# A change to a kernel

A Trainium2 kernel in raw Bass. Each change is traced through the code before it is run; then its result is given, and at the end why.

## The inputs

From the reference program:

~~~python
kernel_name = 'mk_cond_resid_d2_seqx_r8_5a005d'
~~~

The reference program's inputs, by name, type and shape:

~~~text
x: float32 [16, 128, 256]
cond_2048: float32 [16, 256]
L0_cond_W_ih: float32 [256, 768]
L0_cond_W_hh: float32 [256, 768]
L0_cond_b_ih: float32 [768]
L0_cond_b_hh: float32 [768]
L1_cond_ada_w: float32 [256, 1536]
L1_cond_ada_b: float32 [1536]
L1_cond_qkv_w: float32 [256, 6144]
L1_cond_qkv_b: float32 [6144]
L1_cond_out_w: float32 [2048, 256]
L1_cond_out_b: float32 [256]
L1_cond_ffn_w1: float32 [256, 1024]
L1_cond_ffn_b1: float32 [1024]
L1_cond_ffn_w2: float32 [1024, 256]
L1_cond_ffn_b2: float32 [256]
~~~

## The kernel

This version passes the check below. Parts that the changes do not touch are left out, as marked.

~~~python
import concourse.bass as bass
from concourse import mybir
from contextlib import ExitStack
import math
P = 128
B, T, D = 16, 128, 256
KD = D // P
GATES = 3 * D
GM = GATES // P
H, DH = 16, 128
INNER = H * DH
MLP = 4 * D
FM = MLP // P
ADA = 6 * D // P
QUAD = 4
NG = B // QUAD
N = QUAD * T
BS = 8
NBL = T // BS
GB = KD * B
assert BS * B == P
EPS = 1e-6
SCALE = DH ** -0.5
WCOLS = (3 * INNER * KD + H * D + KD * MLP + FM * D)
PB = 4
PC = WCOLS // (NBL * PB)
assert PC * PB * NBL == WCOLS
GK = 32 + 2 * GM
QKV_PIECES = -(-3 * INNER * KD // PC)
HEADS = NG * H
AHEAD = (0, 6, 8, 14)
NA = len(AHEAD)
ITEMS = [(e, n, 1, 0, B, 4, 2 * P) for n in range(NBL - 2) for e in range(NA)]
LAST_ITEMS = {"old": (0, NBL - 2, 1, 0, B, 2, 0), "new": (0, NBL - 1, 1, 0, QUAD, 3, 0), 1: (1, NBL - 2, 2, 0, B, 5, 0),
              "rest": (0, NBL - 1, 1, QUAD, B, 4, 0), 2: (2, NBL - 2, 2, 0, B, 4, 0), 3: (3, NBL - 2, 2, 0, B, 4, 0)}
LAST = {what: len(ITEMS) + i for i, what in enumerate(LAST_ITEMS)}
ITEMS += LAST_ITEMS.values()
WHOLE = [d for d in range(HEADS) if d % H not in AHEAD]
SLOTS = [(which, head) for head in AHEAD for which in range(2)]
SLOTS += [(which, head) for which in range(3) for head in range(H) if (which, head) not in SLOTS]
AHEAD_PIECES = -(-2 * NA * KD * DH // PC)
LAG = 3
TILES = NG * FM
HALF = N // 2
ROWS_AT, BACK_AT = 13, 17
FORWARD, BACK, HIGH = {4: 0, 6: 1}, {11: 0, 12: 1}, {12: 0, 14: 1}
ROW_TILES = {3: (0, 0), 4: (0, 1), 5: (1, 0), 6: (1, 1)}
STATS, CENTRE, MODULATE = {6: 0, 8: 1}, {10: 0, 11: 1}, {12: 0, 14: 1}
VAR = 9
LATER = {4: "rest", 6: 2, 9: 3}
REST_AT, SUM_AT, LOW_AT = 5, 11, 15
AHEAD_PLACE = {0: 0, 2: 1, 4: 2, 6: 3}
SUMS = {4: slice(0, 5), 7: slice(5, BS)}
MOD_FROM = 3
BI, BH, BA, BQ = 0, GM, 2 * GM, 2 * GM + ADA
BV = BQ + 2 * H
BO = BQ + 3 * H
B1 = BO + KD
B2 = B1 + FM
NB = B2 + KD
SH1, SC1, G1, SH2, SC2, G2 = (i * KD for i in range(6))
def build(nc, x, cols_in, cond_rows, gate_rows, W_ih, W_hh, ada_a, ada_r, ada_b, weights, out):
    f32, f16 = mybir.dt.float32, mybir.dt.float16
    ALU, ACT, AX = mybir.AluOpType, mybir.ActivationFunctionType, mybir.AxisListType
    ctx = ExitStack()
    with ctx:
        def sb(name, shape, dt=f32, scope=ctx):
            return scope.enter_context(nc.sbuf_tensor(name, shape, dt))
        def sem(name):
            return ctx.enter_context(nc.semaphore(name))
        ident = sb("ident", [P, P])
        w_hi = sb("w_hi", [P, WCOLS], f16)
        w_lo = sb("w_lo", [P, WCOLS], f16)
# ... lines 74 to 118 left out
        xr2 = sb("xr2", [P, KD, B, T])
        st6 = sb("st6", [P, QUAD, 6])
        part = sb("part", [P, 3, QUAD])
        mean = sb("mean", [P, QUAD])
        msq = sb("msq", [P, QUAD])
        mvar = sb("mvar", [P, QUAD])
        rstd = sb("rstd", [P, QUAD])
        veps = sb("veps", [P, QUAD])
        nat0 = sb("nat0", [P, QUAD, D])
        xn = sb("xn", [P, QUAD, D])
        v_hi = sb("v_hi", [P, 3, N], f16)
        v_lo = sb("v_lo", [P, 3, N], f16)
        pT_hi = sb("pT_hi", [P, QUAD, T], f16)
        pT_lo = sb("pT_lo", [P, QUAD, T], f16)
        aT_hi = sb("aT_hi", [P, 2, N], f16)
        aT_lo = sb("aT_lo", [P, 2, N], f16)
        prob = sb("prob", [P, QUAD, T])
        p_hi = sb("p_hi", [P, N], f16)
        p_lo = sb("p_lo", [P, N], f16)
        mx = sb("mx", [P, QUAD])
        nmx = sb("nmx", [P, QUAD])
        den = sb("den", [P, QUAD])
        rden = sb("rden", [P, QUAD])
        four = sb("four", [P, 4, N], f16)
        bank = [ctx.enter_context(nc.psum_tensor(f"bank{i}", [P, 512], f32)) for i in range(8)]
        wih32, whh32, adaw, adar = (xr[:, :, a:b, :].rearrange("p k n c -> p k (n c)")
                                    for a, b in ((0, 6), (6, 12), (12, 16), (8, 16)))
        yf = xn[:, :, :].rearrange("p j (k t) -> p j k t", k=KD)
        gated = xn[:, :, :].rearrange("p j d -> p (j d)").rearrange("p (k j t) -> p k j t", k=KD, j=QUAD)
        qT_hi, qT_lo, kT_hi, kT_lo = (four[:, i, :] for i in range(4))
        hid_hi, hid_lo = four[:, 0:2, :], four[:, 2:4, :]
# ... lines 150 to 153 left out
        AT_O = KD * 3 * INNER
# ... lines 155 to 159 left out
        w2_hi, w2_lo = (w[:, AT_2:WCOLS].rearrange("p (m c) -> p m c", m=FM) for w in (w_hi, w_lo))
        def sems(names):
            return [sem(n) for n in names.split()]
        stage_in = sems("stage_in0 stage_in1")
# ... lines 164 to 168 left out
         ada_mm, ada_add, ada_ok, piece_hi, piece_lo) = sems(
             "grow_in small_in adaw_in rest_in ident0 ident_ok const_ok zero_ok table_ok state_ok "
             "wih_h wih_l whh_h whh_l gpair0 ghi_ok gpair_ok sel_ok selrz_ok pick_ok rows_mm rows_ok "
             "ada_mm ada_add ada_ok piece_hi piece_lo")
        (r_mm, hn_mm, z_mm, r_ok, z_ok, n_ok, npre_ok, u_ok, hhi_ok, h32_ok, hlo_ok) = sems(
            "r_mm hn_mm z_mm r_ok z_ok n_ok npre_ok u_ok hhi_ok h32_ok hlo_ok")
        xt_hi, xt_lo, xp_lo, qk_mm, qk_h, qk_l = sems("xt_hi xt_lo xp_lo qk_mm qk_h qk_l")
        xr_ok, lb_T, lb_st, lb_ag, lb_ve, lb_r, lb_a, lb_b, lb_B, lb_hi, lb_lo = sems(
            "xr_ok lb_T lb_st lb_ag lb_ve lb_r lb_a lb_b lb_B lb_hi lb_lo")
        (ln_ag, ln_nat, ln_T, ln_st, ln_ve, ln_rstd, ln_xn, ln_B, ln_y, ln_hi, ln_lo) = sems(
            "ln_ag ln_nat ln_T ln_st ln_ve ln_rstd ln_xn ln_B ln_y ln_hi ln_lo")
        (q_mm, k_mm, v_mm, s_mm, a_mm, o_mm, q_h, k_h, v_h, q_l, k_l, v_l, s_mx, s_nm, s_exp, s_rd, s_pn,
         p_h, p_l, p_turn, a_h, a_l, o_gated, o_res) = sems(
             "q_mm k_mm v_mm s_mm a_mm o_mm q_h k_h v_h q_l k_l v_l s_mx s_nm s_exp s_rd s_pn "
             "p_h p_l p_turn a_h a_l o_gated o_res")
        (f_up, f_gelu, f_hi, f_lo, f_down, rest_a, rest_ok, f_out) = sems(
            "f_up f_gelu f_hi f_lo f_down rest_a rest_ok f_out")
        y_out = sem("y_out")
        block = ctx.enter_context(nc.Block())
        halves = (slice(0, GATES // 2), slice(GATES // 2, GATES))
        r_bank, z_bank, n_bank = (bank[0], bank[3]), (bank[1], bank[6]), (bank[2], bank[7])
        r_cols, z_cols = ([ps[:, 0:BS * GB].rearrange("p (t j) -> p t j", t=BS) for ps in pair]
                          for pair in (r_bank, z_bank))
        n_cols = [ps[:, :].rearrange("p (t j s) -> p t j s", t=BS, s=2) for ps in n_bank]
        row_ps, back_ps = bank[5][:, 0:D], bank[5][:, D:2 * D].rearrange("p (k c) -> p k c", k=KD)
        xr_v = xr[:, :, :, :].rearrange("p k n (b t) -> p k b n t", b=B)
        flat_prob = prob[:, :, :].rearrange("p j t -> p (j t)")
        def ahead_place(item, part):
            e, n, blocks, b0, b1, at, col = ITEMS[item]
            width = blocks * BS * (b1 - b0)
            ps = bank[at][:, col + part * width:col + (part + 1) * width].rearrange("p (b t) -> p b t", b=b1 - b0)
            return ps, slice(b0, b1), slice(n * BS, (n + blocks) * BS)
        def a_late(d):
            return d < HEADS - 1 and (d % H in AHEAD or (d + 1) % H in AHEAD)
        def whole_before(d):
            return sum(w < d for w in WHOLE)
        def tall_bank(d, which):
            return bank[which + (6 if d == WHOLE[1] else 0)]
        def down_bank(g, k):
            return bank[4 + k if g % 2 else 3 - 3 * k]
        def up_bank(t):
            return bank[(0, 1, 4, 2)[t] if t < 4 else 1 + t % 2]
        def by_block(ap):
            return ap.rearrange("p j (n t) -> p j n t", t=BS)
        @block.sync
        def _(sp):
            def load_x(n):
                sp.dma_start(x32[:, n % 4, :, :], x[n, :, :, :]).then_inc(x_in[n % 4], 16)
            def load_pieces(r):
                sp.dma_start(stage[:, r % 2, :], weights[:, r * PB * PC:(r + 1) * PB * PC]).then_inc(stage_in[r % 2], 16)
            sp.dma_start(grow[:, :], gate_rows).then_inc(grow_in, 16)
            load_x(0)
            sp.dma_start(small[:, :], cols_in).then_inc(small_in, 16)
            sp.wait_ge(whh_in[0], 16)
            load_x(1)
            sp.wait_ge(whh_in[1], 16)
            sp.dma_start(adaw[:, :, :], ada_a).then_inc(adaw_in, 16)
            sp.dma_start(condR[:, :, :], cond_rows).then_inc(adaw_in, 16)
            sp.dma_start(adab[:, :], ada_b[0:2 * D].unsqueeze(0).broadcast_to([P, 2 * D])).then_inc(adaw_in, 16)
            load_pieces(0)
            load_x(2)
            for r in range(NBL - 1):
                if r > 0:
                    sp.wait_ge(piece_lo, r * PB)
                load_pieces(r + 1)
                if r + 3 < NBL:
                    if r > 0:
                        sp.wait_ge(xr_ok, 2 * r)
                    load_x(r + 3)
                if r == 1:
                    sp.wait_ge(wih_l, 2 * KD)
                    sp.wait_ge(whh_l, 2 * KD)
                    sp.wait_ge(rows_mm, 2)
                    sp.dma_start(adar, ada_r).then_inc(rest_in, 16)
            def turn(d):
                for half_ok, src, dst in ((p_h, p_hi, pT_hi), (p_l, p_lo, pT_lo)):
                    sp.wait_ge(half_ok, d + 1)
                    if d > 0:
                        sp.wait_ge(a_mm, d)
                    sp.dma_start_transpose(dst[:, :, :], src[:, :]).then_inc(p_turn, 16)
            for d in range(HEADS):
                turn(d)
            for g in range(NG - 1):
                sp.wait_ge(f_out, g * QUAD + QUAD)
                quad = slice(g * QUAD, (g + 1) * QUAD)
                sp.dma_start(out[:, :, quad, :], xr2[:, :, quad, :]).then_inc(y_out, 16)
            for j in range(QUAD):
                sp.wait_ge(f_out, (NG - 1) * QUAD + j + 1)
                b = (NG - 1) * QUAD + j
                sp.dma_start(out[:, :, b, :], xr2[:, :, b, :]).then_inc(y_out, 16)
            sp.wait_ge(y_out, 16 * (NG - 1 + QUAD))
        @block.gpsimd
        def _(pool):
# ... lines 262 to 278 left out
            def piece_low(j, t1):
                pool.wait_ge(piece_hi, j + 1)
                pool.wait_ge(hlo_ok, t1 + 1)
                r, i = j // PB, j % PB
                gtt(w_lo[:, j * PC:(j + 1) * PC], stage[:, r % 2, i * PC:(i + 1) * PC], w_hi[:, j * PC:(j + 1) * PC], sub
                    ).then_inc(piece_lo, 1)
            def rows_rstd(n):
                pool.wait_ge(lb_ve, n + 1)
                gtt(rsb[:, :], veb[:, :], nhalf[:, 0:1], ALU.pow).then_inc(lb_r, 1)
            def x_low(n):
                pool.wait_ge(xt_hi, n + 1)
                gtt(xb_lo[:, n % 2, :, :], x32[:, n % 4, :, :], xb_hi[:, n % 2, :, :], sub).then_inc(xp_lo, 1)
            pool.wait_ge(const_ok, 1)
            for r in range(NBL):
# ... lines 293 to 296 left out
                if r < NBL - 2:
                    pool.wait_ge(hlo_ok, t0 + (4 if r > 0 else 5))
                    x_low(r + 2)
                late = 0 if r > 0 else 1
# ... lines 301 to 305 left out
            def norm_rstd(g):
                pool.wait_ge(ln_ve, g + 1)
                gtt(rstd[:, :], veps[:, :], nhalf[:, 0:QUAD], ALU.pow).then_inc(ln_rstd, 1)
            def behind_max(d):
                pool.wait_ge(s_nm, d)
            def norm_low(g, k):
                pool.wait_ge(ln_hi, 2 * g + 2)
                quad = slice(g * QUAD, (g + 1) * QUAD)
                gtt(y_lo[:, k, quad, :], yf[:, :, k, :], y_hi[:, k, quad, :], sub).then_inc(ln_lo, 1)
            def bias_rest(g, k):
                quad = slice(g * QUAD, (g + 1) * QUAD)
                pool.wait_ge(o_res, KD * (g + 1))
                gtt(xr_v[:, k, quad, :, :], xr_v[:, k, quad, :, :],
                    by_block(gb2[:, k, quad].unsqueeze(2).broadcast_to([P, QUAD, T])), add).then_inc(rest_a, 1)
            def sum_rest(g, k):
                quad = slice(g * QUAD, (g + 1) * QUAD)
                pool.wait_ge(rest_a, g * KD + k + 1)
                gtt(xr_v[:, k, quad, :, :], xr_v[:, k, quad, :, :], by_block(xr2[:, k, quad, :]), add
                    ).then_inc(rest_ok, 1)
# ... lines 325 to 344 left out
        def _(pe):
            def product(ps, w, a, start, stop):
                mm = nc.tensor.matmul
                mm(ps, w[0], a[0], start=start, stop=False, skip_group_check=True)
                mm(ps, w[1], a[0], start=False, stop=False, skip_group_check=True)
                return mm(ps, w[0], a[1], start=False, stop=stop, skip_group_check=True)
            def x_bias(n):
                for ps, at, width in ((r_bank, 0, GB), (z_bank, GB, GB), (n_bank, 2 * GB, 2 * GB)):
                    nc.tensor.matmul(ps[n % 2][:, 0:BS * width], gpair[:, :],
                                     pick[:, at:at + width].unsqueeze(1).broadcast_to([GK, BS, width]), start=True,
                                     stop=False, skip_group_check=True)
            def gate_cols(n, m):
                c = slice(m % 2 * B, (m % 2 + 1) * B)
                return (r_cols[n % 2][:, :, c], z_cols[n % 2][:, :, c], n_cols[n % 2][:, :, c, 1])[m // 2]
            def x_products(n, order):
                for m, k, i in order:
                    w, a = ((wih_hi, xb_hi), (wih_lo, xb_hi), (wih_hi, xb_lo))[i]
                    nc.tensor.matmul(gate_cols(n, m), w[:, k, m * P:(m + 1) * P], a[:, n % 2, k, :], start=False,
                                     stop=False, skip_group_check=True)
            def rows_T(n):
                pe.wait_ge(xr_ok, 2 * (n + 1))
                if 0 <= n - MOD_FROM < (ADA - G1) // 2:
                    pe.wait_ge(ada_add, 2 * (n - MOD_FROM + 1))
                for k in range(KD):
                    mm = nc.tensor.transpose(row_ps[:, k * P:(k + 1) * P], xr[:, k, n, :], ident[:, :])
                mm.then_inc(lb_T, 1)
            def rows_back(n):
                pe.wait_ge(lb_b, n + 1)
                for k in range(KD):
                    mm = nc.tensor.transpose(back_ps[:, k, :], rb[:, k * P:(k + 1) * P], ident[:, :])
                mm.then_inc(lb_B, 1)
            def row_modulation(half, k):
                mm = nc.tensor.matmul(bank[5 - half][:, 0:D], condR[:, k, :],
                                      adaw[:, k, half * D:(half + 1) * D], start=(k == 0), stop=(k == KD - 1))
                if k == KD - 1:
                    mm.then_inc(rows_mm, 1)
            def modulation(m):
                for k in range(KD):
                    mm = nc.tensor.matmul(bank[5][:, m % 2 * B:(m % 2 + 1) * B], adar[:, k, (m - G1) * P:(m - G1 + 1) * P], condT[:, k, :],
                                          start=(k == 0), stop=(k == KD - 1))
                mm.then_inc(ada_mm, 1)
# ... lines 386 to 390 left out
            for k in range(KD):
                for half in range(2):
                    pe.wait_ge(wih_l, 2 * k + half + 1)
                    x_products(0, [(m, k, i) for m in range(half * GM // 2, (half + 1) * GM // 2) for i in range(3)])
            before = slice(0, T - BS)
            early, middle, last = slice(0, T - 2 * BS), slice(T - 2 * BS, T - BS), slice(T - BS, T)
            def tall_parts(order, d, which, t):
                n = SLOTS.index((which, d))
                ps = tall_bank(d, which)[:, :].rearrange("p (j t) -> p j t", j=QUAD)[:, :, t]
                for k, i in order:
                    w, y = ((wq_hi, y_hi), (wq_lo, y_hi), (wq_hi, y_lo))[i]
                    mm = nc.tensor.matmul(ps, w[:, n, k, :], y[:, k, 0:QUAD, t], start=t.start == 0 and (k, i) == (0, 0),
                                          stop=(k, i) == (KD - 1, 2), skip_group_check=True)
                return mm
            def ahead(item, parts=(0, 1)):
                e = ITEMS[item][0]
                for part in parts:
                    ps, b, t = ahead_place(item, part)
                    if part == 0:
                        pe.wait_ge(lb_lo, t.stop // BS)
                        if 0 < item < LAST["old"]:
                            pe.wait_ge(qk_l, item)
                        elif item == LAST["rest"]:
                            pe.wait_ge(qk_l, LAST["old"])
                        elif item > LAST["rest"]:
                            pe.wait_ge(qk_l, item)
                    w = SLOTS.index((part, AHEAD[e]))
                    for k in range(KD):
                        mm = product(ps, (wq_hi[:, w, k, :], wq_lo[:, w, k, :]), (y_hi[:, k, b, t], y_lo[:, k, b, t]),
                                     k == 0, k == KD - 1)
                    if part == 1:
                        mm.then_inc(qk_mm, 1)
# ... lines 423 to 426 left out
                def high(m0):
                    for m in range(2):
                        for k in range(KD):
                            for half in (whh_hi, whh_lo):
                                nc.tensor.matmul(out(m0 + m), half[:, k, (m0 + m) * P:(m0 + m + 1) * P],
                                                 h_hi[:, k * B:(k + 1) * B, 1], start=False, stop=False,
                                                 skip_group_check=True)
                def low(m0):
                    for m in range(2):
                        for k in range(KD):
                            mm = nc.tensor.matmul(out(m0 + m), whh_hi[:, k, (m0 + m) * P:(m0 + m + 1) * P],
                                                  h_lo[:, k * B:(k + 1) * B], start=False, stop=k == KD - 1,
                                                  skip_group_check=True)
                    return mm
                def out(m):
                    c = slice(m % 2 * B, (m % 2 + 1) * B)
                    return (r_cols[r % 2][:, s, c], z_cols[r % 2][:, s, c], n_cols[r % 2][:, s, c, 0])[m // 2]
# ... lines 444 to 453 left out
                    low(2).then_inc(z_mm, 1)
                    return
                pe.wait_ge(hhi_ok, t1)
                high(0)
                high(4)
                pe.wait_ge(hlo_ok, t1)
                low(0).then_inc(r_mm, 1)
                low(4).then_inc(hn_mm, 1)
                high(2)
                low(2).then_inc(z_mm, 1)
            products = [(m, k, i) for m in range(GM) for k in range(KD) for i in range(3)]
            share = (0, 0, 7, 9, 22, 25, 31, 32, 36)
            share_0 = (0, 0, 12, 20, 23, 26, 29, 32, 36)
            share_1 = (0, 5, 10, 14, 19, 23, 28, 32, 36)
            for r in range(NBL):
                for s in range(BS):
                    gru_step(r, s)
                    if s == 0 and r > 0:
                        if r == 1:
                            pe.wait_ge(rows_ok, 2)
                        elif r == 2:
                            pe.wait_ge(piece_lo, AHEAD_PIECES)
                        if r > 1:
                            ahead(NA * (r - 2))
                        rows_T(r - 1)
                    elif s == 5 and r > 0:
                        rows_back(r - 1)
                    if 0 <= r - MOD_FROM < (ADA - G1) // 2 and s == 7:
                        pe.wait_ge(rest_in, 16)
                        pe.wait_ge(lb_lo, r)
                        for i in range(2):
                            modulation(G1 + 2 * (r - MOD_FROM) + i)
                    if r < NBL - 1:
                        if s == (1 if r > 1 else 0):
                            x_bias(r + 1)
                            if r > 0:
                                pe.wait_ge(xp_lo, r)
                        elif s == 1 and r == 0:
                            pe.wait_ge(xt_lo, 2)
                        now = share_0 if r == 0 else share_1 if r == 1 else share
                        x_products(r + 1, products[now[s]:now[s + 1]])
                    if r > 1 and s > 0 and s in AHEAD_PLACE:
                        ahead(NA * (r - 2) + AHEAD_PLACE[s])
                    elif s == 7 and r == NBL - 1:
                        ahead(LAST["old"])
                    if r == 0 and s in ROW_TILES:
                        if s == 3:
                            pe.wait_ge(adaw_in, 48)
                        row_modulation(*ROW_TILES[s])
                    elif r == NBL - 1:
                        if s == 1:
                            pe.wait_ge(piece_lo, QKV_PIECES)
# ... lines 506 to 516 left out
            def norm_rows(g):
                pe.wait_ge(o_res, KD * (g + 1))
                pe.wait_ge(ln_y, 2 * g)
                for j in range(QUAD):
                    for k in range(KD):
                        at = (j % 2 * KD + k) * P
                        mm = nc.tensor.transpose(bank[6 + j // 2][:, at:at + P], xr2[:, k, g * QUAD + j, :], ident[:, :])
                    if j % 2:
                        mm.then_inc(ln_T, 1)
            def norm_back(g):
                pe.wait_ge(ln_xn, 2 * g + 2)
                for j in range(QUAD):
                    for k in range(KD):
                        at = (j % 2 * KD + k) * P
                        mm = nc.tensor.transpose(bank[6 + j // 2][:, at:at + P], xn[:, j, k * P:(k + 1) * P], ident[:, :])
                    if j % 2:
                        mm.then_inc(ln_B, 1)
            def pair_rows(g, pair):
                pe.wait_ge(o_res, KD * (g + 1))
                if pair:
                    pe.wait_ge(ln_nat, 2 * g + 1)
                elif g > 0:
                    pe.wait_ge(ln_y, 2 * g)
                for i in range(2 * KD):
                    mm = nc.tensor.transpose(bank[4][:, i * P:(i + 1) * P], xr2[:, i % KD, g * QUAD + 2 * pair + i // KD, :],
                                             ident[:, :])
                mm.then_inc(ln_T, 1)
            def pair_back(g, pair):
                pe.wait_ge(ln_xn, 2 * g + pair + 1)
                if pair:
                    pe.wait_ge(ln_y, 2 * g + 1)
                else:
                    pe.wait_ge(ln_nat, 2 * g + 2)
                for i in range(2 * KD):
                    k = i % KD
                    mm = nc.tensor.transpose(bank[4][:, i * P:(i + 1) * P], xn[:, 2 * pair + i // KD, k * P:(k + 1) * P],
                                             ident[:, :])
                mm.then_inc(ln_B, 1)
            def project_out(d):
                g, head = d // H, d % H
                pe.wait_ge(a_l, d + 1)
                for k in range(KD):
                    if g > 0 and head == 0:
                        pe.wait_ge(o_gated, KD * (g - 1) + k + 1)
                    w = slice(head * D + k * P, head * D + (k + 1) * P)
                    mm = product(bank[6 + k][:, :], (wo_hi[:, w], wo_lo[:, w]), (aT_hi[:, d % 2, :], aT_lo[:, d % 2, :]),
                                 head == 0, head == H - 1)
                if head == H - 1:
                    mm.then_inc(o_mm, 1)
            def tall(d, which, free, ready):
                g, head = d // H, d % H
                pe.wait_ge(free, 1 if d == WHOLE[2] else whole_before(d))
                w = SLOTS.index((which, head))
                for k in range(KD):
                    mm = product(bank[which][:, :], (wq_hi[:, w, k, :], wq_lo[:, w, k, :]),
                                 (y_hi[:, k, g * QUAD:(g + 1) * QUAD, :], y_lo[:, k, g * QUAD:(g + 1) * QUAD, :]),
                                 k == 0, k == KD - 1)
                mm.then_inc(ready, 1)
            def queries(d):
                tall(d, 0, q_l, q_mm)
            def keys(d):
                tall(d, 1, k_l, k_mm)
# ... lines 579 to 600 left out
                if d > 0:
                    pe.wait_ge(s_exp, d)
                for j in range(QUAD):
                    c = slice(j * T, (j + 1) * T)
                    if head in AHEAD:
                        e, b = AHEAD.index(head), g * QUAD + j
                        q, k = (tuple(half[:, e, part, b, :] for half in (qk_hi, qk_lo)) for part in range(2))
                    else:
                        q, k = (qT_hi[:, c], qT_lo[:, c]), (kT_hi[:, c], kT_lo[:, c])
                    mm = product(bank[3][:, c], q, k, j == 0, True)
                mm.then_inc(s_mm, 1)
            def attend(d):
                pe.wait_ge(p_turn, 32 * (d + 1))
                if d == 0:
                    pe.wait_ge(qk_l, LAST[1] + 1)
                if d > 0:
                    pe.wait_ge(a_l, d)
                for j in range(QUAD):
                    c = slice(j * T, (j + 1) * T)
                    mm = product(bank[5][:, c], (v_hi[:, d % 3, c], v_lo[:, d % 3, c]),
                                 (pT_hi[:, j, :], pT_lo[:, j, :]), j == 0, True)
                mm.then_inc(a_mm, 1)
            def up(t):
                g, m = t // FM, t % FM
                quad = slice(g * QUAD, (g + 1) * QUAD)
                if m == 0:
                    pe.wait_ge(ln_lo, KD * (g + 1))
                if t == 2:
                    pe.wait_ge(ln_y, 2 * (NG - 1))
                elif t == 3:
                    pe.wait_ge(v_l, HEADS)
                elif t > 3:
                    pe.wait_ge(f_gelu, t - 1)
                w = slice(m * P, (m + 1) * P)
                for k in range(KD):
                    mm = product(up_bank(t)[:, :], (w1_hi[:, k, w], w1_lo[:, k, w]),
                                 (y_hi[:, k, quad, :], y_lo[:, k, quad, :]), k == 0, k == KD - 1)
                mm.then_inc(f_up, 1)
            def down(t):
# ... lines 640 to 651 left out
                mm.then_inc(f_down, 1)
            def down_half(m, k, half):
                w, c = slice(k * P, (k + 1) * P), slice(half * HALF, (half + 1) * HALF)
                return product(bank[4 + 2 * half + k][:, 0:HALF], (w2_hi[:, m, w], w2_lo[:, m, w]),
                               (hid_hi[:, m % 2, c], hid_lo[:, m % 2, c]), m == 0, m == FM - 1)
            def last_down():
                for half in range(2):
                    pe.wait_ge(f_lo, TILES + half)
                    for k in range(KD):
                        mm = down_half(FM - 1, k, half)
                    mm.then_inc(f_down, 1)
# ... lines 663 to 734 left out
        def _(act):
# ... lines 736 to 739 left out
            def x_high(n):
                act.wait_ge(x_in[n % 4], (n // 4 + 1) * 16)
                nc.scalar.activation(xb_hi[:, n % 2, :, :], x32[:, n % 4, :, :], copy).then_inc(xt_hi, 1)
            def y_high(n):
                act.wait_ge(lb_B, n + 1)
                nc.scalar.activation(y_hi[:, :, :, n * BS:(n + 1) * BS],
                                     back_ps.rearrange("p k (b t) -> p k b t", b=B), copy).then_inc(lb_hi, 1)
            def modulation_out(m):
                act.wait_ge(ada_mm, (m - G1) // 2 * 2 + 2)
                nc.scalar.activation(ada[:, m, :], bank[5][:, m % 2 * B:(m % 2 + 1) * B], ident_f, bias=bT[:, BA + m:BA + m + 1]).then_inc(ada_add, 1)
            def piece_high(j):
                r, i = j // PB, j % PB
                if i == 0:
                    act.wait_ge(stage_in[r % 2], (r // 2 + 1) * 16)
                nc.scalar.activation(w_hi[:, j * PC:(j + 1) * PC], stage[:, r % 2, i * PC:(i + 1) * PC], copy
                                     ).then_inc(piece_hi, 1)
            def ahead_high(item):
                e = ITEMS[item][0]
                act.wait_ge(qk_mm, item + 1)
                for part in range(2):
                    ps, b, t = ahead_place(item, part)
                    at = BQ + part * H + AHEAD[e]
                    op = nc.scalar.activation(qk_hi[:, e, part, b, t], ps, ident_f, bias=bT[:, at:at + 1])
                op.then_inc(qk_h, 1)
            act.wait_ge(zero_ok, 1)
            nc.scalar.activation(zg[:, :], zr[:, :, 0], ACT.Sigmoid).then_inc(table_ok, 1)
            def gate_high(hi, full, landed, done, k, c):
                act.wait_ge(landed[k], 16)
                nc.scalar.activation(hi[:, k, c], full[:, k, c], copy).then_inc(done, 1)
            x_high(0)
            for k in range(KD):
# ... lines 771 to 775 left out
            for r in range(NBL):
                for s in range(BS):
                    t1 = r * BS + (s + 1)
                    act.wait_ge(r_mm, t1)
                    nc.scalar.activation(zr[:, :, 1], r_cols[r % 2][:, s, :], ACT.Sigmoid).then_inc(r_ok, 1)
                    act.wait_ge(z_mm, t1)
                    nc.scalar.activation(zg[:, :], z_cols[r % 2][:, s, :], ACT.Sigmoid).then_inc(z_ok, 1)
                    nc.scalar.activation(zz[:, :, 1], z_cols[r % 2][:, s, :], ACT.Sigmoid, scale=-1.0)
                    act.wait_ge(npre_ok, t1)
                    nc.scalar.activation(nu[:, :, 0], npre[:, :, 1], ACT.Tanh).then_inc(n_ok, 1)
                    if r == 0 and s == 0:
# ... lines 787 to 802 left out
            ahead_high(LAST["new"])
            def norm_high(g, half):
                act.wait_ge(ln_y, 2 * g + half + 1)
                two = slice(2 * half, 2 * half + 2)
                b = slice(g * QUAD + 2 * half, g * QUAD + 2 * half + 2)
                nc.scalar.activation(y_hi[:, :, b, :].rearrange("p k j t -> p j k t"), yf[:, two, :, :], copy
                                     ).then_inc(ln_hi, 1)
            def gate_out(g, k, seqs=range(QUAD)):
                act.wait_ge(o_mm, g + 1)
                if g > 0:
                    act.wait_ge(ln_lo, KD * g)
                for j in seqs:
                    b = g * QUAD + j
                    op = nc.scalar.activation(gated[:, k, j, :], bank[6 + k][:, j * T:(j + 1) * T], ident_f,
                                              bias=gbo[:, k, b:b + 1], scale=ada[:, G1 + k, b:b + 1])
                if seqs[-1] == QUAD - 1:
                    op.then_inc(o_gated, 1)
            def norm_copy(g, pair):
                act.wait_ge(ln_T, 2 * g + pair + 1)
                nc.scalar.activation(nat0[:, 2 * pair:2 * pair + 2, :], bank[4][:, :].rearrange("p (j d) -> p j d", j=2),
                                     copy).then_inc(ln_nat, 1)
            def prob_high(d):
                act.wait_ge(s_pn, d + 1)
                if d > 0:
                    act.wait_ge(p_turn, 32 * d)
                nc.scalar.activation(p_hi[:, :], flat_prob, copy).then_inc(p_h, 1)
            def softmax(d):
                act.wait_ge(s_nm, d + 1)
                if d > 0:
                    act.wait_ge(p_l, d)
                for j in range(QUAD):
                    op = nc.scalar.activation(prob[:, j, :], bank[3][:, j * T:(j + 1) * T], ACT.Exp,
                                              bias=nmx[:, j:j + 1], scale=SCALE, accum_out=den[:, j:j + 1])
                op.then_inc(s_exp, 1)
            def query_high(d):
                act.wait_ge(q_mm, whole_before(d) + 1)
                if d > 1:
                    act.wait_ge(s_mm, d)
                nc.scalar.activation(qT_hi[:, :], tall_bank(d, 0)[:, :], ident_f,
                                     bias=bT[:, BQ + d % H:BQ + d % H + 1]).then_inc(q_h, 1)
            def key_high(d):
                act.wait_ge(k_mm, whole_before(d) + 1)
                nc.scalar.activation(kT_hi[:, :], tall_bank(d, 1)[:, :], ident_f,
                                     bias=bT[:, BQ + H + d % H:BQ + H + d % H + 1]).then_inc(k_h, 1)
            def value_high(d):
                act.wait_ge(v_mm, d + 1)
                nc.scalar.activation(v_hi[:, d % 3, :], bank[2][:, :], copy).then_inc(v_h, 1)
            def attend_high(d):
                act.wait_ge(a_mm, d + 1)
                nc.scalar.activation(aT_hi[:, d % 2, :], bank[5][:, :], ident_f,
                                     bias=bT[:, BV + d % H:BV + d % H + 1]).then_inc(a_h, 1)
            def feed_forward(t, parts=(slice(0, N),)):
                a = t % 2
                act.wait_ge(f_up, t + 1)
                if t > 1:
                    act.wait_ge(f_lo, t - 1)
                    act.wait_ge(f_down, t - 1)
                for i, c in enumerate(parts):
                    nc.scalar.activation(hf[:, a, c], up_bank(t)[:, c], ACT.Gelu,
                                         bias=bT[:, B1 + t % FM:B1 + t % FM + 1]).then_inc(f_gelu, 1)
                    act.wait_ge(f_gelu, t + i + 1)
                    nc.scalar.activation(hid_hi[:, a, c], hf[:, a, c], copy).then_inc(f_hi, 1)
            query_high(1)
            key_high(1)
# ... lines 867 to 921 left out
        def _(dve):
# ... lines 923 to 927 left out
            def spread(src, n):
                return src.unsqueeze(2).broadcast_to([P, n, B])
# ... lines 930 to 935 left out
            def gate_low(lo, full, hi, high, done, k, c, no):
                dve.wait_ge(high, no)
                tt(lo[:, k, c], full[:, k, c], hi[:, k, c], ALU.subtract).then_inc(done, 1)
            def x_low(n):
                dve.wait_ge(xt_hi, n + 1)
                tt(xb_lo[:, n % 2, :, :], x32[:, n % 4, :, :], xb_hi[:, n % 2, :, :], ALU.subtract).then_inc(xt_lo, 1)
# ... lines 942 to 954 left out
            def rows_sum(n, t):
                dve.wait_ge(h32_ok, n * BS + t.stop)
                tt(xr[:, :, n, :].rearrange("p k (b t) -> p k b t", b=B)[:, :, :, t],
                   x32[:, n % 4, :, :].rearrange("p k (t b) -> p k b t", b=B)[:, :, :, t],
                   hs[:, n % 2, t, :, 1].rearrange("p t (k b) -> p k b t", b=B), ALU.add).then_inc(xr_ok, 1)
            def rows_stats(n):
                dve.wait_ge(lb_T, n + 1)
                nc.vector.bn_stats(stb[:, :], row_ps).then_inc(lb_st, 1)
            def rows_var(n):
                dve.wait_ge(lb_st, n + 1)
                nc.vector.bn_aggr(mvb[:, :], stb[:, :]).then_inc(lb_ag, 1)
                dve.wait_ge(lb_ag, n + 1)
                nc.vector.tensor_scalar_add(veb[:, :], mvb[:, 1:2], EPS).then_inc(lb_ve, 1)
            def rows_scale(n):
                dve.wait_ge(lb_ag, n + 1)
                dve.wait_ge(rows_ok, 2)
                stt(ra[:, :], row_ps, mvb[:, 0:1], scale_rows[:, :], ALU.subtract, ALU.mult).then_inc(lb_a, 1)
            def rows_shift(n):
                dve.wait_ge(lb_a, n + 1)
                dve.wait_ge(lb_r, n + 1)
                stt(rb[:, :], ra[:, :], rsb[:, :], shift_rows[:, :], ALU.mult, ALU.add).then_inc(lb_b, 1)
            def y_low(n):
                dve.wait_ge(lb_hi, n + 1)
                at = slice(n * BS, (n + 1) * BS)
                tt(y_lo[:, :, :, at], back_ps.rearrange("p k (b t) -> p k b t", b=B), y_hi[:, :, :, at],
                   ALU.subtract).then_inc(lb_lo, 1)
            def row_modulation(half):
                dve.wait_ge(rows_mm, half + 1)
                if half == 0:
                    tt(shift_rows[:, :], bank[5][:, 0:D], adab[:, 0:D], ALU.add).then_inc(rows_ok, 1)
                else:
                    stt(scale_rows[:, :], bank[4][:, 0:D], 1.0, adab[:, D:2 * D], ALU.add, ALU.add
                        ).then_inc(rows_ok, 1)
            def modulation_gates():
                dve.wait_ge(ada_add, ADA - G1)
                nc.vector.tensor_scalar_add(ada[:, SC2:SC2 + KD, :], ada[:, SC2:SC2 + KD, :], 1.0).then_inc(ada_ok, 1)
                for dst, gate_tile, bias in ((gbo, G1, BO), (gb2, G2, B2)):
                    tt(dst[:, :, :], ada[:, gate_tile:gate_tile + KD, :], spread(bT[:, bias:bias + KD], KD), ALU.mult
                       ).then_inc(ada_ok, 1)
            def ahead_low(item, parts=(0, 1)):
                e = ITEMS[item][0]
                dve.wait_ge(qk_h, item + 1)
                for part in parts:
                    ps, b, t = ahead_place(item, part)
                    at = BQ + part * H + AHEAD[e]
                    op = stt(qk_lo[:, e, part, b, t], ps, bT[:, at:at + 1], qk_hi[:, e, part, b, t], ALU.add, ALU.subtract)
                    if part == 1:
                        op.then_inc(qk_l, 1)
            row_work = {0: rows_stats, 1: rows_var, 2: rows_scale, 3: rows_shift, 5: y_low}
            for r in range(NBL):
                for s in range(BS):
# ... lines 1006 to 1013 left out
                    before = hs[:, 1 - r % 2, BS - 1, :, 1] if s == 0 else hs[:, r % 2, s - 1, :, 1]
                    tt(nu[:, :, 1], zg[:, :], before, ALU.mult).then_inc(u_ok, 1)
                    dve.wait_ge(u_ok, t1)
                    dve.wait_ge(n_ok, t1)
# ... lines 1018 to 1023 left out
                    dve.wait_ge(h32_ok, t1)
                    tt(h_lo[:, :], hs[:, r % 2, s, :, 1], h_hi[:, :, 1], ALU.subtract).then_inc(hlo_ok, 1)
                    if r > 0 and s in row_work:
                        row_work[s](r - 1)
# ... lines 1028 to 1042 left out
            def rows(g, j):
                return nat0[:, j, :] if g < NG - 1 else bank[6 + j // 2][:, j % 2 * D:(j % 2 + 1) * D]
            def norm_stats(g, pair):
                if g < NG - 1:
                    dve.wait_ge(ln_nat, 2 * g + pair + 1)
                else:
                    dve.wait_ge(ln_T, 2 * g + pair + 1)
                for j in (2 * pair, 2 * pair + 1):
                    nc.vector.bn_stats(st6[:, j, :], rows(g, j)).then_inc(ln_st, 1)
            def norm_var(g):
                dve.wait_ge(ln_st, g * QUAD + QUAD)
                even_mean, even_m2, odd_mean, odd_m2 = (st6[:, :, i] for i in (1, 2, 4, 5))
                tt(part[:, 0, :], even_mean, odd_mean, ALU.add).then_inc(ln_ag, 1)
                tt(part[:, 1, :], even_mean, odd_mean, ALU.subtract).then_inc(ln_ag, 1)
                tt(part[:, 2, :], even_m2, odd_m2, ALU.add).then_inc(ln_ag, 1)
                dve.wait_ge(ln_ag, g * 6 + 3)
                ts(mean[:, :], part[:, 0, :], 0.5, None, ALU.mult).then_inc(ln_ag, 1)
                stt(msq[:, :], part[:, 1, :], 0.25, part[:, 1, :], ALU.mult, ALU.mult).then_inc(ln_ag, 1)
                ts(mvar[:, :], part[:, 2, :], 1.0 / D, EPS, ALU.mult, ALU.add).then_inc(ln_ag, 1)
                dve.wait_ge(ln_ag, g * 6 + 6)
                tt(veps[:, :], msq[:, :], mvar[:, :], ALU.add).then_inc(ln_ve, 1)
            def norm_scale(g, pair):
                dve.wait_ge(ln_rstd, g + 1)
                for j in (2 * pair, 2 * pair + 1):
                    op = ts(xn[:, j, :], rows(g, j), mean[:, j:j + 1], rstd[:, j:j + 1],
                            ALU.subtract, ALU.mult)
                op.then_inc(ln_xn, 1)
            def norm_modulate(g, pair):
                dve.wait_ge(ln_B, 2 * g + pair + 1)
                if g > 0:
                    dve.wait_ge(ln_lo, KD * g)
                turned = bank[4] if g < NG - 1 else bank[6 + pair]
                for i in range(2 * KD):
                    j, k = 2 * pair + i // KD, i % KD
                    b = g * QUAD + j
                    op = ts(yf[:, j, k, :], turned[:, i * P:(i + 1) * P], ada[:, SC2 + k, b:b + 1],
                            ada[:, SH2 + k, b:b + 1], ALU.mult, ALU.add)
                op.then_inc(ln_y, 1)
            def score_max(d):
                dve.wait_ge(s_mm, d + 1)
                nc.vector.reduce_max(mx[:, :], bank[3][:, :].rearrange("p (j s) -> p j s", j=QUAD),
                                     AX.X).then_inc(s_mx, 1)
                dve.wait_ge(s_mx, d + 1)
                nc.vector.tensor_scalar_mul(nmx[:, :], mx[:, :], -SCALE).then_inc(s_nm, 1)
            def value_low(d):
                dve.wait_ge(v_h, d + 1)
                tt(v_lo[:, d % 3, :], bank[2][:, :], v_hi[:, d % 3, :], ALU.subtract).then_inc(v_l, 1)
            def prob_low(d):
                dve.wait_ge(p_h, d + 1)
                tt(p_lo[:, :], flat_prob, p_hi[:, :], ALU.subtract).then_inc(p_l, 1)
            def softmax(d):
                dve.wait_ge(s_exp, d + 1)
                nc.vector.reciprocal(rden[:, :], den[:, :]).then_inc(s_rd, 1)
                dve.wait_ge(s_rd, d + 1)
                tt(prob[:, :, :], prob[:, :, :], rden[:, :].unsqueeze(2).broadcast_to([P, QUAD, T]),
                   ALU.mult).then_inc(s_pn, 1)
            def query_low(d):
                dve.wait_ge(q_h, whole_before(d) + 1)
                stt(qT_lo[:, :], tall_bank(d, 0)[:, :], bT[:, BQ + d % H:BQ + d % H + 1], qT_hi[:, :], ALU.add,
                    ALU.subtract).then_inc(q_l, 1)
            def key_low(d):
                dve.wait_ge(k_h, whole_before(d) + 1)
                stt(kT_lo[:, :], tall_bank(d, 1)[:, :], bT[:, BQ + H + d % H:BQ + H + d % H + 1], kT_hi[:, :], ALU.add,
                    ALU.subtract).then_inc(k_l, 1)
            def attend_low(d):
                dve.wait_ge(a_h, d + 1)
                stt(aT_lo[:, d % 2, :], bank[5][:, :], bT[:, BV + d % H:BV + d % H + 1], aT_hi[:, d % 2, :], ALU.add,
                    ALU.subtract).then_inc(a_l, 1)
            def residual(g, k):
                quad = slice(g * QUAD, (g + 1) * QUAD)
                dve.wait_ge(o_gated, KD * g + k + 1)
                tt(by_block(xr2[:, k, quad, :]), by_block(gated[:, k, :, :]), xr_v[:, k, quad, :, :], ALU.add
                   ).then_inc(o_res, 1)
            def feed_forward(t, parts=(slice(0, N),)):
                for i, c in enumerate(parts):
                    dve.wait_ge(f_hi, t + i + 1)
                    tt(hid_lo[:, t % 2, c], hf[:, t % 2, c], hid_hi[:, t % 2, c], ALU.subtract).then_inc(f_lo, 1)
            def sum_group(g, seqs):
                dve.wait_ge(f_down, (g + 1) * FM + (seqs[0] // 2 if g == NG - 1 else 0))
                dve.wait_ge(rest_ok, KD * (g + 1))
                for j in seqs:
# ... lines 1124 to 1215 left out
def kernel(**inputs):
# ... lines 1217 to 1224 left out
    def by_partition(w):
        return w.reshape(-1, P, w.shape[-1]).transpose(1, 0, 2)
# ... lines 1227 to 1249 left out
    for name, value in host.items():
        v = _np.ascontiguousarray(value)
        arrays[f"in_{name}"] = v
        args.append(nc.dram_tensor(f"in_{name}", v.shape, mybir.dt.from_np(v.dtype), kind="ExternalInput").ap())
    args.append(nc.dram_tensor("out", (P, KD, B, T), mybir.dt.float32, kind="ExternalOutput").ap())
# ... lines 1255 to 1259 left out
~~~

## The check

Each version is built for the chip and then run in the instruction-level simulator with its race detector on. The run must end, and the outputs must be finite and agree with the reference within bounds. A version can fail by a data race, a semaphore race, a deadlock, NaN or inf, wrong values, a read of memory that it has not written, or a refusal by the build. The simulator fills memory that was never written with NaN and refuses most reads of bytes that still belong to an earlier tile.

## Change 1, to the kernel above

~~~diff
--- before.py
+++ after.py
@@ -47,6 +47,7 @@
 ROW_TILES = {3: (0, 0), 4: (0, 1), 5: (1, 0), 6: (1, 1)}
 STATS, CENTRE, MODULATE = {6: 0, 8: 1}, {10: 0, 11: 1}, {12: 0, 14: 1}
 VAR = 9
+TWO_FROM = 10
 LATER = {4: "rest", 6: 2, 9: 3}
 REST_AT, SUM_AT, LOW_AT = 5, 11, 15
 AHEAD_PLACE = {0: 0, 2: 1, 4: 2, 6: 3}
@@ -128,13 +129,11 @@
         xn = sb("xn", [P, QUAD, D])
         v_hi = sb("v_hi", [P, 3, N], f16)
         v_lo = sb("v_lo", [P, 3, N], f16)
-        pT_hi = sb("pT_hi", [P, QUAD, T], f16)
-        pT_lo = sb("pT_lo", [P, QUAD, T], f16)
+        pT0 = sb("pT0", [P, 2, N], f16)
         aT_hi = sb("aT_hi", [P, 2, N], f16)
         aT_lo = sb("aT_lo", [P, 2, N], f16)
         prob = sb("prob", [P, QUAD, T])
-        p_hi = sb("p_hi", [P, N], f16)
-        p_lo = sb("p_lo", [P, N], f16)
+        p0 = sb("p0", [P, 2, N], f16)
         mx = sb("mx", [P, QUAD])
         nmx = sb("nmx", [P, QUAD])
         den = sb("den", [P, QUAD])
@@ -200,6 +199,14 @@
             return ps, slice(b0, b1), slice(n * BS, (n + blocks) * BS)
         def a_late(d):
             return d < HEADS - 1 and (d % H in AHEAD or (d + 1) % H in AHEAD)
+        p_bufs, pT_bufs = ([(first[:, 0, :], first[:, 1, :]), (w_hi[:, at:at + N], w_lo[:, at:at + N])]
+                           for first, at in ((p0, 0), (pT0, N)))
+        def p_parts(d):
+            return p_bufs[d % 2 if d > TWO_FROM else 0]
+        def pT_parts(d):
+            return [half.rearrange("p (j t) -> p j t", j=QUAD) for half in pT_bufs[d % 2 if d > TWO_FROM else 0]]
+        def p_before(d):
+            return d if d <= TWO_FROM else d - 1
         def whole_before(d):
             return sum(w < d for w in WHOLE)
         def tall_bank(d, which):
@@ -241,11 +248,11 @@
                     sp.wait_ge(rows_mm, 2)
                     sp.dma_start(adar, ada_r).then_inc(rest_in, 16)
             def turn(d):
-                for half_ok, src, dst in ((p_h, p_hi, pT_hi), (p_l, p_lo, pT_lo)):
+                for half_ok, src, dst in zip((p_h, p_l), p_parts(d), pT_parts(d)):
                     sp.wait_ge(half_ok, d + 1)
                     if d > 0:
-                        sp.wait_ge(a_mm, d)
-                    sp.dma_start_transpose(dst[:, :, :], src[:, :]).then_inc(p_turn, 16)
+                        sp.wait_ge(a_mm, p_before(d))
+                    sp.dma_start_transpose(dst, src).then_inc(p_turn, 16)
             for d in range(HEADS):
                 turn(d)
             for g in range(NG - 1):
@@ -463,6 +470,7 @@
                 low(2).then_inc(z_mm, 1)
             products = [(m, k, i) for m in range(GM) for k in range(KD) for i in range(3)]
             share = (0, 0, 7, 9, 22, 25, 31, 32, 36)
+            share_m = (0, 0, 7, 10, 24, 27, 33, 36, 36)
             share_0 = (0, 0, 12, 20, 23, 26, 29, 32, 36)
             share_1 = (0, 5, 10, 14, 19, 23, 28, 32, 36)
             for r in range(NBL):
@@ -490,7 +498,7 @@
                                 pe.wait_ge(xp_lo, r)
                         elif s == 1 and r == 0:
                             pe.wait_ge(xt_lo, 2)
-                        now = share_0 if r == 0 else share_1 if r == 1 else share
+                        now = share_0 if r == 0 else share_1 if r == 1 else share_m if 0 <= r - MOD_FROM < (ADA - G1) // 2 else share
                         x_products(r + 1, products[now[s]:now[s + 1]])
                     if r > 1 and s > 0 and s in AHEAD_PLACE:
                         ahead(NA * (r - 2) + AHEAD_PLACE[s])
@@ -618,7 +626,7 @@
                 for j in range(QUAD):
                     c = slice(j * T, (j + 1) * T)
                     mm = product(bank[5][:, c], (v_hi[:, d % 3, c], v_lo[:, d % 3, c]),
-                                 (pT_hi[:, j, :], pT_lo[:, j, :]), j == 0, True)
+                                 [half[:, j, :] for half in pT_parts(d)], j == 0, True)
                 mm.then_inc(a_mm, 1)
             def up(t):
                 g, m = t // FM, t % FM
@@ -824,8 +832,8 @@
             def prob_high(d):
                 act.wait_ge(s_pn, d + 1)
                 if d > 0:
-                    act.wait_ge(p_turn, 32 * d)
-                nc.scalar.activation(p_hi[:, :], flat_prob, copy).then_inc(p_h, 1)
+                    act.wait_ge(p_turn, 32 * p_before(d))
+                nc.scalar.activation(p_parts(d)[0], flat_prob, copy).then_inc(p_h, 1)
             def softmax(d):
                 act.wait_ge(s_nm, d + 1)
                 if d > 0:
@@ -1089,7 +1097,7 @@
                 tt(v_lo[:, d % 3, :], bank[2][:, :], v_hi[:, d % 3, :], ALU.subtract).then_inc(v_l, 1)
             def prob_low(d):
                 dve.wait_ge(p_h, d + 1)
-                tt(p_lo[:, :], flat_prob, p_hi[:, :], ALU.subtract).then_inc(p_l, 1)
+                tt(p_parts(d)[1], flat_prob, p_parts(d)[0], ALU.subtract).then_inc(p_l, 1)
             def softmax(d):
                 dve.wait_ge(s_exp, d + 1)
                 nc.vector.reciprocal(rden[:, :], den[:, :]).then_inc(s_rd, 1)
~~~

### Trace

1. The hunks, in order.
 - `TWO_FROM = 10` is a new constant.
 - `pT_hi/pT_lo` become `pT0 [P,2,N]`; `p_hi/p_lo` become `p0 [P,2,N]`.
 - New helpers `p_bufs`, `pT_bufs`, `p_parts`, `pT_parts`, `p_before` add second buffers in `w_hi/w_lo[:, 0:512]` (p) and `[:, 512:1024]` (pT).
 - SP `turn`: sources and destinations come from the helpers; the a_mm wait becomes `p_before(d)`.
 - `share_m` is a new split of x_products, used for rounds 3 to 6.
 - `attend` reads `pT_parts(d)`.
 - ACT `prob_high`: the p_turn wait becomes `32 * p_before(d)`, and the destination is `p_parts(d)[0]`.
 - DVE `prob_low` writes `p_parts(d)[1]`.

2. Space and shapes. The old four f16 tiles took 4 × 1024 bytes per partition. The new two take 2 × 2048, so there is no growth. `first[:, 0, :]` is [P,512]; `pT_parts` turns it into [P,4,128], the shape of the old tile. `zip` pairs (p_h, hi, pT hi) and (p_l, lo, pT lo). `product` indexes `a[0]` and `a[1]`, so a list works. The second pT buffer starts at column 512, byte 1024 of its row, and the second p buffer at column 0. The Trainium skill's DMA page asks for 2-byte dtype, an SBUF destination, a partition count that is a multiple of 16 and 32-byte alignment. The offsets inside the tensor meet that and the dtype is f16. No new operand looks illegal.

3. Do live weights sit in columns 0:1024? `SLOTS` begins (0,0), (1,0), (0,6), (1,6), and each slot is KD*DH = 256 columns, which `AHEAD_PIECES = -(-2 * NA * KD * DH // PC)` confirms for the front of the array. Columns 0:1024 therefore hold the query and key weights of heads 0 and 6. `tall` uses `SLOTS.index((which, head))` for WHOLE heads only, and WHOLE excludes heads 0, 6, 8, 14 in every group. The readers of these slots are the `ahead` items with e = 0 and e = 1. The view definition of wq_hi is left out, but the layout constants agree.

4. When is the last such read? Items with e = 0 end with "old", "new", "rest"; e = 1 ends with item 1. `LATER = {4: "rest", 6: 2, 9: 3}` puts the ACT and DVE consumption of the deferred ones at 4, 6 and 9, though its loop is left out. attend(0) waits `qk_l, LAST[1] + 1`, so item 1 is over by then. The first write to the area is prob_high(11), as `d > TWO_FROM` and 11 % 2 = 1. It waits s_pn 12, which follows s_exp 12 and s_mm 12. Matmuls complete in program order, so scores(11) completes after the earlier ahead products. For "rest", ACT and DVE consumption through qk_mm and qk_h gives a further path. Overwriting the weights closes, given placement at 4.

5. Who writes buffer 1 before it is read? For d = 11: ACT writes `w_hi[:, 0:512]`, DVE writes `w_lo[:, 0:512]`, SP transposes both into columns 512:1024 after p_h 12 and p_l 12, and attend(11) reads after p_turn 384. Names match on all engines.

6. `share_m = (0, 0, 7, 10, 24, 27, 33, 36, 36)`. ADA = 12 and G1 = 4, so the range is r = 3..6. Slices are s=0 none, s=1 0:7, 7:10, 10:24, 24:27, 27:33, 33:36, s=7 none. All 36 products are covered once. x_bias(r+1) and the xp_lo wait are at s == 1, ahead of the first product. Targets remain in the other-parity banks. This closes.

7. Buffer reuse by wait value. d = 10: buffer 0, a_mm 10, p_turn 320, as before. d = 11: buffer 1, a_mm 10, p_turn 320. d = 12: buffer 0, last used at 10; `p_before(12)` = 11, so SP waits a_mm 11 (attend(10) done) and ACT waits p_turn 352. d = 13: buffer 1, a_mm 12, p_turn 384. d = 63: a_mm 62, p_turn 1984. As plain counts these are right. The question is whether p_turn 352 still means "turns 0..10 landed".

8. Before the change: turn(11) could not be issued until SP saw a_mm 11, that is attend(10), which itself waited p_turn 352. prob_high(11) waited p_turn 352 as well. So each turn's 32 increments were complete before the next turn was issued, and one semaphore served. The two DMAs of one turn shared it harmlessly, since only their total was waited on.

9. After the change: turn(10) issues hi and lo, which take p_turn from 320 to 352. prob_high(11) waits `32 * 10` = 320, already met before turn(10) was issued. p_h therefore reaches 12 without turn(10) landing. SP then tests a_mm >= 10, which is attend(9), and issues the hi transpose of turn(11) with `.then_inc(p_turn, 16)`. Other printed waits on this path: softmax(11) on ACT waits p_l 11 (prob_low(10)), and scores(11) waits s_exp 11. None involves p_turn 352.

10. Consequence: with turn(10) lo unfinished, increments of turn(11) hi may bring p_turn to 352. attend(10) waits `p_turn, 32 * (d + 1)` = 352 and may then read pT0's lo half early. prob_high(12), also on 352, may overwrite p0's hi half while turn(10) reads it. The Trainium skill's DMA page says completion is not FIFO per issuing engine and that two DMAs in flight sharing a semaphore can meet a wait early; it asks for one semaphore per in-flight slot. This kernel does so for `x_in[n % 4]` and `stage_in[r % 2]`, but p_turn stays single.

11. Could left-out program order restore it? If PE placed attend(10) before scores(11), or ACT placed attend_high(10) before prob_high(11), turn(11) would follow p_turn 352. Those loop bodies are left out. The printed functions do not force it, and such an order would leave the second buffer with nothing to overlap. Removing exactly the waits a_mm d and p_turn 32*d makes sense only where scores(d) runs ahead of attend(d-1). This cannot be settled from printed lines alone.

12. Weighing: weight reuse, shapes, counts and the product split hold. The two relaxed waits let two turns be in flight on one p_turn, so the waits at 352 and every later one can be met by different increments. The forecast is a semaphore race first seen around turn(10)/turn(11), with a data race on p0 or pT0 behind it. The remaining chance of passing lies in the hidden engine order.

Verdict before the run: it fails with a semaphore race (chance of passing: 32 in 100).

### Result

The version failed with a semaphore race.

~~~text
SemaphoreRace: SP (I-187) increments semaphore 195:p_turn from 352 to 368 and is not ordered after PE (I-8274)'s wait for it >= 352, which can be met by SP (I-181) (incremented it to 336), SP (I-184) (incremented it to 352) and also by SP (I-184) (incremented it to 352) and this update: on hardware the wait may pass after either.
~~~

## Trying a fix

Steps 9 and 10 found this. I-181 and I-184 are turn(10)'s two transposes, the update is turn(11)'s first, and the PE wait is attend(10)'s 352. Each buffer needs its own semaphore with its own count, in `turn`, `attend` and `prob_high`, while both relaxed waits stay.

~~~diff
--- before.py
+++ after.py
@@ -184,4 +184,5 @@
             "f_up f_gelu f_hi f_lo f_down rest_a rest_ok f_out")
         y_out = sem("y_out")
+        p_turns = (p_turn, sem("p_turn1"))
         block = ctx.enter_context(nc.Block())
         halves = (slice(0, GATES // 2), slice(GATES // 2, GATES))
@@ -206,4 +207,7 @@
         def pT_parts(d):
             return [half.rearrange("p (j t) -> p j t", j=QUAD) for half in pT_bufs[d % 2 if d > TWO_FROM else 0]]
+        def turn_done(d):
+            slots = [e % 2 if e > TWO_FROM else 0 for e in range(d + 1)]
+            return p_turns[slots[d]], 32 * slots.count(slots[d])
         def p_before(d):
             return d if d <= TWO_FROM else d - 1
@@ -253,5 +257,5 @@
                     if d > 0:
                         sp.wait_ge(a_mm, p_before(d))
-                    sp.dma_start_transpose(dst, src).then_inc(p_turn, 16)
+                    sp.dma_start_transpose(dst, src).then_inc(turn_done(d)[0], 16)
             for d in range(HEADS):
                 turn(d)
@@ -619,5 +623,5 @@
                 mm.then_inc(s_mm, 1)
             def attend(d):
-                pe.wait_ge(p_turn, 32 * (d + 1))
+                pe.wait_ge(*turn_done(d))
                 if d == 0:
                     pe.wait_ge(qk_l, LAST[1] + 1)
@@ -833,5 +837,5 @@
                 act.wait_ge(s_pn, d + 1)
                 if d > 0:
-                    act.wait_ge(p_turn, 32 * p_before(d))
+                    act.wait_ge(*turn_done(p_before(d) - 1))
                 nc.scalar.activation(p_parts(d)[0], flat_prob, copy).then_inc(p_h, 1)
             def softmax(d):
~~~

Turn(11) now raises `p_turn1` to 32, so only turn(10) can bring `p_turn` to 352. Turn(12) next raises `p_turn`, after a_mm 11 and hence after attend(10)'s wait; turn(13) likewise follows attend(11). ACT waits on turn 10 before prob_high(12). One semaphore more should fit. The risks are a left-out user of `p_turn` with the old counts, and a hidden data race on the reused weight columns or on `v_hi`. Chance of passing: 85 in 100.

The patched version passed the check.

The pass confirms that one semaphore per buffer removes the race, with both relaxed waits kept, so the patch cures the fault and gives up no printed overlap; the patched version was not run on a chip. The feared left-out user of `p_turn` and data race on the weight columns or `v_hi` did not show. The edits to `turn`, `attend` and `prob_high` were tested only together, and the printed code shows no other place to mend.

## Why change 1 failed

On a DMA completion semaphore such as `p_turn`, an increment that a wait did not count is safe only when it is ordered after that wait or after the increments that the wait counted. The Trainium skill's DMA page gives the ground for transfers: two DMAs in flight on one semaphore can satisfy a wait before the earlier has landed, which that page reports seen on trn2.

In the passing kernel, `sp.wait_ge(a_mm, d)` kept each turn behind the previous `attend`, and so behind the landing of the previous turn. On a chip, attend(10) could read stale pT0 data (this kernel not run there).

The trace in hindsight. The forecast was right, and by the reported cause. Step 9 decided it, and step 10 named the wait that is exposed. One clause is too broad: step 12 says every later wait can be met by different increments, but attend(63) waits for 2048, the total of all 64 turns, which only all of them together can reach. Step 11 left open whether hidden engine order restored the old ordering; the message settles that it does not. Step 4 rested on left-out placement of the "rest" item. The patched version keeps the same weight-area buffers, so that doubt closes for the check. Step 10's second fault, prob_high(12) overwriting p0 early, is closed in the patched version, where that wait is for 352 on a semaphore that turn(11) does not raise.

To carry over. When a buffer pair lets two DMAs be in flight and the waits are relaxed by one trip, check, for each wait on a completion semaphore, that every increment it does not count is ordered after that wait or after the increments it does count. One semaphore per buffer gives that here. Transfers whose total alone is waited on, as the two transposes of one turn, may share a semaphore.
